# A change to a kernel

A Trainium2 kernel in raw Bass. Each change is traced through the code before it is run; then its result is given, and at the end why.

## The inputs

From the reference program:

~~~python
kernel_name = 'mk_xattn_ffn_d4_seqx_r8_d3de52'
~~~

The reference program's inputs, by name, type and shape:

~~~text
x: float32 [8, 128, 512]
ctx_4096: float32 [8, 128, 512]
pos_BxS2: int32 [8, 128]
mask_Bx1x4096_ff1: float32 [8, 1, 512]
mask_BxSxS2_ik0: int32 [8, 128, 128]
L0_xattn_Wq: float32 [64, 128]
L0_xattn_bq: float32 [64]
L0_xattn_Wk: float32 [64, 128]
L0_xattn_bk: float32 [64]
L0_xattn_Wv: float32 [64, 128]
L0_xattn_bv: float32 [64]
L0_xattn_Wo: float32 [128, 64]
L0_xattn_bo: float32 [128]
L0_ffn_A: float32 [8, 16, 512]
L0_ffn_B: float32 [8, 512, 16]
L0_ffn_Wr: float32 [8, 512]
L0_ffn_br: float32 [8]
L1_xattn_conv_w: float32 [1, 2, 7]
L1_xattn_bn_gamma: float32 [1]
L1_xattn_bn_beta: float32 [1]
L1_ffn_W_base: float32 [512, 512]
L1_ffn_b_base: float32 [512]
L1_ffn_W_router: float32 [8, 512]
L1_ffn_lora_A: float32 [8, 16, 512]
L1_ffn_lora_B: float32 [8, 512, 16]
L2_xattn_Wq: float32 [512, 512]
L2_xattn_Wk: float32 [512, 128]
L2_xattn_Wv: float32 [512, 128]
L2_xattn_Wo: float32 [512, 512]
L2_ffn_W_gate: float32 [1376, 512]
L2_ffn_W_up: float32 [1376, 512]
L2_ffn_W_down: float32 [512, 1376]
L3_xattn_Wq: float32 [512, 4096]
L3_xattn_Wk: float32 [512, 1024]
L3_xattn_Wv: float32 [512, 1024]
L3_xattn_Wo: float32 [4096, 512]
L3_ffn_up: float32 [16, 32, 128]
L3_ffn_down: float32 [16, 128, 32]
L3_ffn_perm: int32 [512]
~~~

## The kernel

This version passes the check below. Parts that the changes do not touch are left out, as marked.

~~~python
from contextlib import ExitStack
import concourse.bass as bass
from concourse import mybir
from concourse.alu_op_type import AluOpType as ALU
import numpy as np
F32 = mybir.dt.float32
F32R = mybir.dt.float32r
BF16 = mybir.dt.bfloat16
I32 = mybir.dt.int32
ACT = mybir.ActivationFunctionType
AX = mybir.AxisListType
P = 128
B = 8
D = 512
KT = D // P
TOK = B * P
HALF = TOK // 2
F2 = 1376
FT = [P] * (F2 // P) + [F2 % P]
FGROUPS = [range(0, 4), range(4, 8), range(8, 11)]
RING, STAGE = 10, 5
N_CRUCIAL = 76
N_REST = P - N_CRUCIAL
ROUNDS = 7
DUMMY, TAKEN = 3.0e38, -3.4028234663852886e38
BIG = 1.0e9
EPS = 1e-5
U_L0F = 0
U_L1F = U_L0F + 2
U_L2X = U_L1F + 6
U_L2F = U_L2X + 19
U_L3X = U_L2F + 3 * len(FT)
U_L3F = U_L3X + 80
N_UNITS = U_L3F + 2
C_RA, C_RM, C_EXT, C_ONE = range(4)
C_IOTA = 4
N_CON = C_IOTA + KT
# ... lines 38 to 41 left out
def constants():
    p = np.arange(P)
    con = np.zeros((P, N_CON), np.float32)
    hi = p % 2 == 0
    con[:, C_RA], con[:, C_RM] = np.where(hi, 1, -1), np.where(hi, 0, 1)
    con[:, C_EXT] = p + 192
    con[:, C_ONE] = p % 32 == 24
    for k in range(KT):
        con[:, C_IOTA + k] = p + P * k
    t = np.arange(512, dtype=np.float32)[:, None]
    inv = (1.0 / np.float32(10000.0) ** (np.arange(0, P, 2, dtype=np.float32) / np.float32(P))).astype(np.float32)
    ang = np.concatenate([t * inv, t * inv], 1).astype(np.float32)
    sin = np.sin(ang)
    sin[:, :64] *= -1
    tabs = np.stack([np.cos(ang), sin]).astype(np.float32).reshape(2, KT, P, P)
    rep = np.zeros((P, 8, P), np.float32)
    e = np.arange(8)
    for i in range(4):
        which, half = i // 2, i % 2
        for h in range(4):
            row = 64 * which + 8 * (4 * half + h)
            for part, places in enumerate((((0, 16), (8,)), ((0, 8), (16,)))[which]):
                for at in places:
                    rep[row + e, 2 * i + part, 32 * h + at + e] = 1
    r = np.arange(32) % 16
    pick4 = np.zeros((32, 4, P), np.float32)
    block4 = np.zeros((32, 4, P), np.float32)
    pick4[np.arange(32), r // 4] = -1
    block4[np.arange(32), r % 4] = 1
    place = np.zeros((B, B, P), np.float32)
    for b in range(B):
        place[b, b, 24::32] = 1
    rep = np.concatenate([rep.reshape(P, 8 * P), np.zeros((P, 8 * P), np.float32)], 1)
    rep[:32, 8 * P:8 * P + 512] = pick4.reshape(32, 512)
    return {"rep": rep, "block4": block4, "place": place, "con": con, "ident": np.eye(P, dtype=np.float32), "tabs": tabs,
            "iota": np.broadcast_to(np.arange(512, dtype=np.float32), (P, 512)).copy()}
def lay_out(i):
    c = np.ascontiguousarray
    def tiles(w):
        return w.reshape(KT, P, -1).transpose(1, 0, 2).reshape(P, -1)
    def lora(a):
        return a.reshape(P, -1)
    units = [tiles(lora(i["L0_ffn_A"]).T), i["L0_ffn_B"].transpose(0, 2, 1).reshape(P, D)]
# ... lines 85 to 87 left out
    wq = i["L2_xattn_Wq"].reshape(D, 2, 4, 4, 16).transpose(0, 1, 3, 2, 4)
    wq = np.repeat(wq[:, :, :, :, None], 2, 4).reshape(D, 2, 4, P)
    wo = i["L2_xattn_Wo"].reshape(2, 4, 4, 16, D).transpose(0, 2, 1, 3, 4)
    wo = np.concatenate([wo, np.zeros_like(wo)], 3).reshape(2, 4, P, D)
    wk = np.repeat(i["L2_xattn_Wk"].reshape(D, 2, 4, 1, 16), 2, 3).reshape(D, 2, P)
    for s in range(2):
        q = [tiles(wq[:, s, r]) for r in range(4)]
        units += q + [tiles(wk[:, s]), tiles(i["L2_xattn_Wv"])] if s == 0 else [tiles(wk[:, s])] + q
        units += [wo[s, r] for r in range(4)]
# ... lines 97 to 130 left out
X_BEFORE = [B * n for n in (0, 1, 2, 3, 4, 6, 9, 17)]
# ... lines 132 to 135 left out
XD_CX = B * 4
XD_L2X = B * 4
XD_L2F = B * 6
XD_L3X = B * 9
XD_L3F = B * 17
XD_END = B * 18
# ... lines 142 to 145 left out
LN_L2X = (4, 2)
LN_L2F = (5, 3)
# ... lines 148 to 150 left out
    def __init__(self, step):
        self.step, self.next = step, 0
    def upto(self, n):
        while self.next < min(n, N_UNITS):
            self.step(self.next)
            self.next += 1
def program(nc, d, out):
    with ExitStack() as ctx:
        def sem(name):
            return ctx.enter_context(nc.semaphore(name))
        def sb(name, shape, dt=F32, where=ctx):
            return where.enter_context(nc.sbuf_tensor(name, shape, dt))
        bank = [ctx.enter_context(nc.psum_tensor(f"bank{i}", [P, 512], F32)) for i in range(8)]
        X = sb("X", [P, B, D])
# ... lines 165 to 167 left out
        probs = sb("probs", [P, 3, 512])
        probsT = sb("probsT", [P, 3, 512])
        nbias = sb("nbias", [P, 4, 4])
        psums = sb("psums", [P, 4, 4])
        rsums = sb("rsums", [P, 4, 4])
        xn = sb("xn", [P, 4, D])
        ident = sb("ident", [P, P])
        con = sb("con", [P, N_CON])
# ... lines 176 to 237 left out
        er = ExitStack()
        tabs = sb("tabs", [P, 2, KT, P], F32, er)
        pos_i = sb("pos_i", [P, TOK], I32, er)
        hot = sb("hot", [P, KT, TOK], F32, er)
# ... lines 242 to 251 left out
        ef.close()
# ... lines 253 to 265 left out
        er.close()
        eA.close()
        eB = ExitStack()
        xTh_b = sb("xTh_b", [P, KT, TOK], F32R, eB)
        xTl_b = sb("xTl_b", [P, KT, TOK], F32R, eB)
        cx = ExitStack()
        cTh = sb("cTh", [P, KT, TOK], F32R, cx)
        cTl = sb("cTl", [P, KT, TOK], F32R, cx)
        e2 = ExitStack()
        q2 = sb("q2", [P, 4, TOK], F32, e2)
        k2 = sb("k2", [P, TOK], F32, e2)
        v2 = sb("v2", [P, B, 8, 32], F32, e2)
        onT_h = sb("onT_h", [P, 2, 512], F32R, e2)
        onT_l = sb("onT_l", [P, 2, 512], F32R, e2)
# ... lines 280 to 286 left out
        e3 = ExitStack()
# ... lines 288 to 295 left out
        e3.close()
# ... lines 297 to 310 left out
        ctx_n = stage[:, 3:5, :]
# ... lines 312 to 315 left out
        def f32(ap):
            return ap.bitcast(F32)
# ... lines 318 to 333 left out
        v_chain = sem("v_chain")
        p_chain = sem("p_chain")
        ln_st, ln_mv, ln_rstd, ln_xn, ln_t, ln_hi, ln_lo = [sem(f"ln_{n}") for n in ("st", "mv", "rstd", "xn", "t", "hi", "lo")]
        ln_ve = sem("ln_ve")
        x_done = sem("x_done")
        chains = {}
        def link(eng, chain, ins):
            chains[chain.name] = chains.get(chain.name, 0) + 1
            ins.then_inc(chain, 1)
            eng.wait_ge(chain, chains[chain.name])
        owed = [0]
        def mm3(out_ap, wh, wl, mh, ml, start, stop):
            ins = nc.tensor.matmul(out_ap, wh, mh, start=start, stop=False)
            if owed[0]:
                ins.then_inc(w_used, owed[0])
                owed[0] = 0
            nc.tensor.matmul(out_ap, wh, ml, start=False, stop=False)
            return nc.tensor.matmul(out_ap, wl, mh, start=False, stop=stop)
        def place_of(u):
            return (u + 8) % RING
        def slot(u):
            return ring_h[:, place_of(u), :], ring_l[:, place_of(u), :]
        def col(k, parts=slice(None)):
            return con[parts, k:k + 1]
        def ln_step(v, n_ln, b):
            if 1 <= b <= B:
                if X_BEFORE[n_ln]:
                    v.wait_ge(x_done, X_BEFORE[n_ln] - B + b)
                nc.vector.bn_stats(stats[:, b - 1, :], X[:, b - 1, :]).then_inc(ln_st, 1)
            if b >= 2:
                v.wait_ge(ln_st, B * n_ln + b - 1)
                nc.vector.bn_aggr(mv[:, b - 2, :], stats[:, b - 2, :]).then_inc(ln_mv, 1)
        def ln_pool(g, n_ln):
            for b in range(B + 1):
                if b < B:
                    g.wait_ge(ln_mv, B * n_ln + b + 1)
                    nc.gpsimd.tensor_scalar(vare[:, b:b + 1], mv[:, b, 1:2], EPS, 1.0, ALU.add, ALU.mult).then_inc(ln_ve, 1)
                if b >= 1:
                    g.wait_ge(ln_ve, B * n_ln + b)
                    nc.gpsimd.tensor_tensor(rstd[:, b - 1:b], vare[:, b - 1:b], mhalf[:, b - 1:b], ALU.pow).then_inc(ln_rstd, 1)
# ... lines 374 to 377 left out
        def by_tile(ap):
            return ap.rearrange("p (k t) -> p k t", k=KT)
        def ln_dve(v, n_ln, n, th, tl):
            def low_half(b):
                v.wait_ge(ln_hi, B * n + b + 1)
                cut = slice(b * P, (b + 1) * P)
                nc.vector.tensor_tensor(tl[:, :, cut], by_tile(bank[6 + b % 2][:]),
                                        f32(th[:, :, cut]), ALU.subtract).then_inc(ln_lo, 1)
            for b in range(B):
                if b >= 4:
                    v.wait_ge(ln_t, B * n + b - 3)
                ln_norm(v, n_ln, b, xn[:, b % 4, :]).then_inc(ln_xn, 1)
                if b >= 2:
                    low_half(b - 2)
            low_half(B - 2)
            low_half(B - 1)
        def ln_pe(t, n):
            for b in range(B):
                t.wait_ge(ln_xn, B * n + b + 1)
                if b >= 2:
                    t.wait_ge(ln_lo, B * n + b - 1)
                for k in range(KT):
                    ins = nc.tensor.transpose(bank[6 + b % 2][:, k * P:(k + 1) * P],
                                              xn[:, b % 4, k * P:(k + 1) * P], ident[:, :])
                ins.then_inc(ln_t, 1)
        def ln_act(a, n, th):
            for b in range(B):
                a.wait_ge(ln_t, B * n + b + 1)
                nc.scalar.activation(th[:, :, b * P:(b + 1) * P], by_tile(bank[6 + b % 2][:]),
                                     ACT.Copy).then_inc(ln_hi, 1)
# ... lines 408 to 460 left out
        f_tl = sem("f_tl")
        f_y = sem("f_y")
        def router_act(a, i):
            a.wait_ge(f_mx, i + 1)
            nc.scalar.activation(sc[:, 0, :, :], lg[:, :, 0:8], ACT.Exp).then_inc(f_e, 1)
            for j in range(2):
                a.wait_ge(f_t, 2 * i + j + 1)
                nc.scalar.activation(lowT_h[:, j * 512:(j + 1) * 512], bank[4 + j][:], ACT.Copy).then_inc(f_th, 1)
# ... lines 469 to 568 left out
        c_lo = sem("c_lo")
        def chunk(k):
            return (probs, probsT)[k % 2][:, 0:2, :].rearrange("p a f -> p (a f)")
        a2_pj = sem("a2_pj")
        a2_pf = sem("a2_pf")
        a2_one = sem("a2_one")
        a2_s = sem("a2_s")
        a2_mx = sem("a2_mx")
        a2_e = sem("a2_e")
        a2_t = sem("a2_t")
        a2_pt = sem("a2_pt")
        a2_pv = sem("a2_pv")
        a2_rc = sem("a2_rc")
        a2_pn = sem("a2_pn")
        a2_oh = sem("a2_oh")
        a2_ol = sem("a2_ol")
        a2_y = sem("a2_y")
        def pj2(s, j):
            return 12 + j if s else (j - 2) % 12 if j < 10 and j >= 2 else 8 + (j if j < 2 else j - 8)
        def unit2(s, kind, r=0):
            return U_L2X + ({"q": 0, "k": 4, "v": 5, "o": 6} if s == 0 else {"k": 10, "q": 11, "o": 15})[kind] + r
# ... lines 590 to 627 left out
        def _(sp):
# ... lines 629 to 679 left out
            if XD_CX:
                sp.wait_ge(x_done, B)
            for k in range(KT):
                if k == 2:
                    load.upto(U_L2X + 10)
# ... lines 685 to 702 left out
        def _(g):
# ... lines 704 to 739 left out
            lo.upto(U_L2X + 4)
            lo.upto(U_L2X + 4)
            ln_pool(g, LN_L2X[0])
            lo.upto(U_L2X + 10)
# ... lines 744 to 747 left out
            lo.upto(U_L2X + 12)
            for n in range(64):
                g.wait_ge(a2_rc, n + 1)
                pb = by_tile(xn[:, n % 4, :])
                nc.gpsimd.tensor_tensor(pb, pb, rsums[:, n % 4, :].unsqueeze(2).to_broadcast((P, 4, P)), ALU.mult).then_inc(a2_pn, 1)
                if n == 31:
                    lo.upto(U_L2X + 16)
                elif n == 32:
                    lo.upto(U_L2X + 20)
                elif n % 32 >= 16 and n % 4 == 0:
                    lo.upto(U_L2X + 12 + n // 32 * 8 + (n % 32 - 12) // 4)
            lo.upto(U_L2X + 25)
# ... lines 760 to 788 left out
        def _(a):
# ... lines 790 to 905 left out
            router_act(a, 1)
            hi.upto(U_L2X + 4)
            def context_hi(k):
                if XD_CX:
                    a.wait_ge(x_done, XD_CX)
                a.wait_ge(s_ctxT[k % 2], 16 * (k // 2 + 1))
                nc.scalar.activation(cTh[:, k, :], chunk(k), ACT.Copy).then_inc(c_hi, 1)
            def copied2(s, j):
                i = pj2(s, j)
                a.wait_ge(a2_pj, i + 1)
                half = j if j < 2 else (j - 2) // 4
                c = slice(half * HALF, (half + 1) * HALF)
                if j < 2:
                    nc.scalar.activation(k2[:, c], bank[6 + i % 2][:], ACT.Copy).then_inc(a2_pf, 1)
                else:
                    nc.scalar.activation(q2[:, (j - 2) % 4, c], bank[6 + i % 2][:], ACT.Copy, scale=-0.25).then_inc(a2_pf, 1)
            hi.upto(U_L2X + 4)
            for s in range(2):
                if s == 0:
                    ln_act(a, LN_L2X[1], xTh_b)
                    for j in range(2, 10):
                        copied2(0, j)
                        if j == 2:
                            hi.upto(U_L2X + 10)
                        if j < 2 + KT:
                            context_hi(j - 2)
                    copied2(0, 0)
                    copied2(0, 1)
                    a.wait_ge(a2_one, 1)
                    for half in range(2):
                        a.wait_ge(a2_pj, 11 + half)
                        nc.scalar.activation(v2[:, 4 * half:4 * half + 4, :, 0:16],
                                             bank[6 + half][:].rearrange("p (b h e) -> p b h e", b=4, h=8), ACT.Copy).then_inc(a2_pf, 1)
                    hi.upto(U_L2X + 12)
                else:
                    for j in range(2):
                        copied2(s, j)
                    hi.upto(U_L2X + 20)
                    for j in range(2, 10):
                        copied2(s, j)
                for l in range(37):
                    n = 32 * s + l
                    m = n - 3
                    if 3 <= l < 35:
                        a.wait_ge(a2_t, m + 1)
                        if m >= 3:
                            a.wait_ge(a2_pv, m - 2)
                        nc.scalar.activation(probsT[:, m % 3, :], bank[3 + m % 2][:], ACT.Copy).then_inc(a2_pt, 1)
                    if l < 32:
                        a.wait_ge(a2_mx, n + 1)
                        if n >= 4:
                            a.wait_ge(a2_t, n - 3)
                        for r in range(4):
                            c = slice(r * P, (r + 1) * P)
                            ins = nc.scalar.activation(xn[:, n % 4, c], bank[n % 3][:, c], ACT.Exp,
                                                       bias=nbias[:, n % 4, r:r + 1], scale=-1.0,
                                                       accum_out=psums[:, n % 4, r:r + 1])
                        ins.then_inc(a2_e, 1)
                    if l >= 8 and l % 4 == 0:
                        m = 8 * s + (l - 8) // 4
                        a.wait_ge(a2_pv, 4 * m + 4)
                        if m >= 2:
                            a.wait_ge(a2_y, m - 1)
                        nc.scalar.activation(onT_h[:, m % 2, :], bank[5 + m % 2][:], ACT.Copy).then_inc(a2_oh, 1)
                    if l >= 16 and l % 4 == 0 and l < 32:
                        hi.upto(U_L2X + 12 + 8 * s + (l - 12) // 4)
                hi.upto(U_L2X + (16 if s == 0 else 25))
            def high2(n, group, i):
                a.wait_ge(g_h, n + 1)
                if i:
                    a.wait_ge(g_y, B * i)
                f, half = n // 2 - group[0], n % 2
                nc.scalar.activation(hid_h[:, f, half * HALF:(half + 1) * HALF], hid[:, n % 2, :], ACT.Copy).then_inc(g_hh, 1)
# ... lines 979 to 1060 left out
        def _(v):
# ... lines 1062 to 1081 left out
            def tiles_of(k):
                return range(k // ROUNDS * 4, k // ROUNDS * 4 + 4)
# ... lines 1084 to 1241 left out
            nc.vector.memset(v2[:, :, :, :], 0.0).then_inc(a2_one, 1)
            ln_dve(v, *LN_L2X, xTh_b, xTl_b)
            for s in range(2):
                for l in range(42):
                    n = 32 * s + l
                    if 10 <= l < 39 and l % 4 == 2:
                        b = (l - 10) // 4
                        v.wait_ge(a2_y, 8 * s + b + 1)
                        if s:
                            v.wait_ge(x_done, XD_L2X + B)
                        nc.vector.tensor_tensor(X[:, b, :], X[:, b, :], bank[7][:], ALU.add).then_inc(x_done, 1)
                        if s:
                            ln_step(v, LN_L2F[0], b)
                    if 1 <= l < 33:
                        m = n - 1
                        v.wait_ge(a2_e, m + 1)
                        if m >= 4:
                            v.wait_ge(a2_pn, m - 3)
                        nc.vector.reciprocal(rsums[:, m % 4, :], psums[:, m % 4, :]).then_inc(a2_rc, 1)
                    if l < 32:
                        v.wait_ge(a2_s, n + 1)
                        nc.vector.tensor_reduce(nbias[:, n % 4, :], by_tile(bank[n % 3][:]), AX.X, ALU.min).then_inc(a2_mx, 1)
                    if 9 <= l < 38 and l % 4 == 1:
                        m = 8 * s + (l - 9) // 4
                        v.wait_ge(a2_oh, m + 1)
                        nc.vector.tensor_tensor(onT_l[:, m % 2, :], bank[5 + m % 2][:], f32(onT_h[:, m % 2, :]),
                                                ALU.subtract).then_inc(a2_ol, 1)
            ln_step(v, LN_L2F[0], B)
            ln_step(v, LN_L2F[0], B + 1)
            def low2(n, group):
                v.wait_ge(g_hh, n + 1)
                f, half = n // 2 - group[0], n % 2
                c = slice(half * HALF, (half + 1) * HALF)
                nc.vector.tensor_tensor(hid_l[:, f, c], hid[:, n % 2, :], f32(hid_h[:, f, c]), ALU.subtract).then_inc(g_hl, 1)
# ... lines 1276 to 1396 left out
        def _(t):
            used = [0]
            def unit(u):
                t.wait_ge(w_lo, u + 1)
                return slot(u)
# ... lines 1402 to 1588 left out
            def piece2(i, uh, ul, th, tl, half):
                if i >= 2:
                    t.wait_ge(a2_pf, i - 1)
                for k in range(KT):
                    kc, c = slice(k * P, (k + 1) * P), slice(half * HALF, (half + 1) * HALF)
                    ins = mm3(bank[6 + i % 2][:], uh[:, kc], ul[:, kc], th[:, k, c], tl[:, k, c], k == 0, k == KT - 1)
                ins.then_inc(a2_pj, 1)
            def queries2(s):
                for half in range(2):
                    for r in range(4):
                        uh, ul = unit(unit2(s, "q", r))
                        piece2(pj2(s, 2 + 4 * half + r), uh, ul, xTh_b, xTl_b, half)
                owed[0] += 4
            def keys2(s):
                uh, ul = unit(unit2(s, "k"))
                for half in range(2):
                    piece2(pj2(s, half), uh, ul, cTh, cTl, half)
                owed[0] += 1
            for s in range(2):
                if s == 0:
                    ln_pe(t, LN_L2X[1])
                    t.wait_ge(ln_lo, B * (LN_L2X[1] + 1))
                    queries2(0)
                    t.wait_ge(c_lo, KT)
                    keys2(0)
                    uh, ul = unit(unit2(0, "v"))
                    for half in range(2):
                        t.wait_ge(a2_pf, 9 + half)
                        for b in range(4 * half, 4 * half + 4):
                            o, c = bank[6 + half][:, b % 4 * P:(b % 4 + 1) * P], slice(b * P, (b + 1) * P)
                            for k in range(KT):
                                kc = slice(k * P, (k + 1) * P)
                                ins = mm3(o, cTh[:, k, c], cTl[:, k, c], uh[:, kc], ul[:, kc], k == 0, k == KT - 1)
                        ins.then_inc(a2_pj, 1)
                    owed[0] += 1
                else:
                    t.wait_ge(x_done, XD_L2X + B)
                    keys2(1)
                    queries2(1)
                t.wait_ge(a2_pf, 12 if s == 0 else 22)
                for l in range(41):
                    n = 32 * s + l
                    if l < 32:
                        b, gr = l // 4, slice(32 * (l % 4), 32 * (l % 4) + 16)
                        c = slice(b * P, (b + 1) * P)
                        if n >= 3:
                            t.wait_ge(a2_e, n - 2)
                        for r in range(4):
                            ins = nc.tensor.matmul(bank[n % 3][:, r * P:(r + 1) * P], q2[gr, r, c], k2[gr, c], start=True, stop=True)
                        ins.then_inc(a2_s, 1)
                    m = n - 3
                    if 3 <= l < 35:
                        t.wait_ge(a2_pn, m + 1)
                        if m >= 2:
                            t.wait_ge(a2_pt, m - 1)
                        for r in range(4):
                            c = slice(r * P, (r + 1) * P)
                            ins = nc.tensor.transpose(bank[3 + m % 2][:, c], xn[:, m % 4, c], ident[:, :])
                        ins.then_inc(a2_t, 1)
                    m = n - 4
                    if 4 <= l < 36:
                        t.wait_ge(a2_pt, m + 1)
                        o = m // 4
                        if m % 4 == 0 and o >= 2:
                            t.wait_ge(a2_ol, o - 1)
                        gr = 32 * (m % 4)
                        nc.tensor.matmul(bank[5 + o % 2][gr:gr + 32, :], v2[:, o % 8, 4 * s + m % 4, :], probsT[:, m % 3, :],
                                         start=True, stop=True, tile_position=(0, gr)).then_inc(a2_pv, 1)
                    if l >= 9 and l % 4 == 1:
                        m = 8 * s + (l - 9) // 4
                        t.wait_ge(a2_ol, m + 1)
                        if m % 8:
                            t.wait_ge(x_done, XD_L2X + m)
                        for r in range(4):
                            c = slice(r * P, (r + 1) * P)
                            uh, ul = unit(unit2(s, "o", r))
                            ins = mm3(bank[7][:], onT_h[:, m % 2, c], onT_l[:, m % 2, c], uh, ul, r == 0, r == 3)
                        ins.then_inc(a2_y, 1)
                owed[0] += 4
# ... lines 1668 to 1822 left out
def kernel(**inputs):
# ... lines 1824 to 1829 left out
    for name, a in lay_out({k: _np.asarray(v) for k, v in inputs.items()}).items():
        arrays[f"in_{name}_dram"] = a
        d[name] = nc.dram_tensor(f"in_{name}_dram", a.shape, _mybir.dt.from_np(a.dtype), kind="ExternalInput").ap()
    out = nc.dram_tensor("out_0_dram", (B, P, D), _mybir.dt.float32, kind="ExternalOutput").ap()
# ... lines 1834 to 1837 left out
~~~

## The check

Each version is built for the chip and then run in the instruction-level simulator with its race detector on. The run must end, and the outputs must be finite and agree with the reference within bounds. A version can fail by a data race, a semaphore race, a deadlock, NaN or inf, wrong values, a read of memory that it has not written, or a refusal by the build. The simulator fills memory that was never written with NaN and refuses most reads of bytes that still belong to an earlier tile. The race detector takes semaphore waits and drains, with what follows from them, as order. Queue order serves between TensorE's matmuls and transposes, except in the row-tile case below; on another engine it does not order a compute instruction's write after an earlier compute instruction's read, whatever the distance. It also counts as data races, when nothing orders them, two engines on one PSUM bank and 32-partition quadrant, reads included; two matmuls from different row tiles of one tiling mode into one bank and quadrant; and two Pool instructions in which different Q7 cores both read or both write the same 16 partitions, the cores being counted from each operand's start partition. A wait on an engine's compute instruction covers its earlier compute instructions. Most reads of SBUF or PSUM bytes last written under another tensor's name are refused, padding included.

## Change 1, to the kernel above

~~~diff
--- before.py
+++ after.py
@@ -28,13 +28,14 @@
 U_L0F = 0
 U_L1F = U_L0F + 2
 U_L2X = U_L1F + 6
-U_L2F = U_L2X + 19
+U_L2F = U_L2X + 10
 U_L3X = U_L2F + 3 * len(FT)
 U_L3F = U_L3X + 80
 N_UNITS = U_L3F + 2
 C_RA, C_RM, C_EXT, C_ONE = range(4)
 C_IOTA = 4
-N_CON = C_IOTA + KT
+C_BLK = C_IOTA + KT
+N_CON = C_BLK + 8
 W0QK, W0V, W0O = 0, 128, 192
 N_W0 = 320
 B0V, B0F, N_B0 = 128, 192, 704
@@ -48,6 +49,8 @@
     con[:, C_ONE] = p % 32 == 24
     for k in range(KT):
         con[:, C_IOTA + k] = p + P * k
+    for h in range(8):
+        con[:, C_BLK + h] = p // 16 == h
     t = np.arange(512, dtype=np.float32)[:, None]
     inv = (1.0 / np.float32(10000.0) ** (np.arange(0, P, 2, dtype=np.float32) / np.float32(P))).astype(np.float32)
     ang = np.concatenate([t * inv, t * inv], 1).astype(np.float32)
@@ -85,15 +88,10 @@
     wb = i["L1_ffn_W_base"].T
     units += [tiles(lora(i["L1_ffn_lora_A"]).T)] + [wb[k * P:(k + 1) * P] for k in range(KT)]
     units += [i["L1_ffn_lora_B"].transpose(0, 2, 1).reshape(P, D)]
-    wq = i["L2_xattn_Wq"].reshape(D, 2, 4, 4, 16).transpose(0, 1, 3, 2, 4)
-    wq = np.repeat(wq[:, :, :, :, None], 2, 4).reshape(D, 2, 4, P)
-    wo = i["L2_xattn_Wo"].reshape(2, 4, 4, 16, D).transpose(0, 2, 1, 3, 4)
-    wo = np.concatenate([wo, np.zeros_like(wo)], 3).reshape(2, 4, P, D)
-    wk = np.repeat(i["L2_xattn_Wk"].reshape(D, 2, 4, 1, 16), 2, 3).reshape(D, 2, P)
-    for s in range(2):
-        q = [tiles(wq[:, s, r]) for r in range(4)]
-        units += q + [tiles(wk[:, s]), tiles(i["L2_xattn_Wv"])] if s == 0 else [tiles(wk[:, s])] + q
-        units += [wo[s, r] for r in range(4)]
+    wq = i["L2_xattn_Wq"].reshape(D, 8, 4, 16)
+    units += [tiles(i["L2_xattn_Wk"]), tiles(i["L2_xattn_Wv"])] + [tiles(wq[:, :, r]) for r in range(4)]
+    wo = i["L2_xattn_Wo"].reshape(2, 4, 2, 32, D).transpose(0, 2, 1, 3, 4).reshape(4, P, D)
+    units += [wo[j] for j in range(4)]
     zeros = np.zeros((D, P - FT[-1]), np.float32)
     gate, up, down = i["L2_ffn_W_gate"].T, i["L2_ffn_W_up"].T, i["L2_ffn_W_down"].T
     gate, up = np.concatenate([gate, zeros], 1), np.concatenate([up, zeros], 1)
@@ -128,17 +126,17 @@
     }
     out.update(constants())
     return {k: c(v) for k, v in out.items()}
-X_BEFORE = [B * n for n in (0, 1, 2, 3, 4, 6, 9, 17)]
+X_BEFORE = [B * n for n in (0, 1, 2, 3, 4, 5, 8, 16)]
 XD_L0A = B * 0
 XD_L0F = B * 1
 XD_L1X = B * 2
 XD_L1F = B * 3
-XD_CX = B * 4
+XD_CX = B * 3
 XD_L2X = B * 4
-XD_L2F = B * 6
-XD_L3X = B * 9
-XD_L3F = B * 17
-XD_END = B * 18
+XD_L2F = B * 5
+XD_L3X = B * 8
+XD_L3F = B * 16
+XD_END = B * 17
 LN_L0A = (0, 0)
 LN_L0F = (1, 0)
 LN_L1X = (2, 1)
@@ -235,10 +233,6 @@
         ea.close()
         e0.close()
         g0h, g0l, upd = xnh, xnl, pvs
-        er = ExitStack()
-        tabs = sb("tabs", [P, 2, KT, P], F32, er)
-        pos_i = sb("pos_i", [P, TOK], I32, er)
-        hot = sb("hot", [P, KT, TOK], F32, er)
         ef = ExitStack()
         xTh_a = sb("xTh_a", [P, KT, TOK], F32R, ef)
         xTl_a = sb("xTl_a", [P, KT, TOK], F32R, ef)
@@ -249,6 +243,11 @@
         rt = sb("rt", [P, 4, B], F32, ef)
         sc = sb("sc", [P, 2, B, 8], F32, ef)
         t8 = sb("t8", [P, B, 8], F32, ef)
+        er = ExitStack()
+        tabs = sb("tabs", [P, 2, KT, P], F32, er)
+        pos_i = sb("pos_i", [P, TOK], I32, er)
+        hot = sb("hot", [P, KT, TOK], F32, er)
+        er.close()
         ef.close()
         ex = ExitStack()
         xnf = sb("xnf", [P, B, D], F32, ex)
@@ -263,20 +262,23 @@
         tmpx = sb("tmpx", [P, 2, 512], F32, ex)
         ones_f = sb("ones_f", [P, P], F32, ex)
         ex.close()
-        er.close()
         eA.close()
         eB = ExitStack()
         xTh_b = sb("xTh_b", [P, KT, TOK], F32R, eB)
-        xTl_b = sb("xTl_b", [P, KT, TOK], F32R, eB)
+        el = ExitStack()
+        xTl_b = sb("xTl_b", [P, KT, TOK], F32R, el)
+        el.close()
+        v2 = sb("v2", [P, B, 8, 48], F32, eB)
+        kh2 = sb("kh2", [P, TOK], F32R, eB)
         cx = ExitStack()
-        cTh = sb("cTh", [P, KT, TOK], F32R, cx)
-        cTl = sb("cTl", [P, KT, TOK], F32R, cx)
         e2 = ExitStack()
-        q2 = sb("q2", [P, 4, TOK], F32, e2)
-        k2 = sb("k2", [P, TOK], F32, e2)
-        v2 = sb("v2", [P, B, 8, 32], F32, e2)
-        onT_h = sb("onT_h", [P, 2, 512], F32R, e2)
-        onT_l = sb("onT_l", [P, 2, 512], F32R, e2)
+        qh = sb("qh", [P, 4, TOK], F32R, e2)
+        ql = sb("ql", [P, 4, TOK], F32R, e2)
+        on2 = sb("on2", [P, 2, 256], F32, e2)
+        onT_h = sb("onT_h", [P, 2, 256], F32R, e2)
+        onT_l = sb("onT_l", [P, 2, 256], F32R, e2)
+        one2 = sb("one2", [P, 48], F32, e2)
+        rs2 = sb("rs2", [P, 256], F32, e2)
         e2.close()
         eg = ExitStack()
         silu = sb("silu", [P, 2, 512], F32, eg)
@@ -293,6 +295,8 @@
         o3l = sb("o3l", [P, 2, 512], F32R, e3)
         mask3 = sb("mask3", [P, B, P], I32, e3)
         big = sb("big", [P, P], F32, e3)
+        cTh = sb("cTh", [P, KT, TOK], F32R, e3)
+        cTl = sb("cTl", [P, KT, TOK], F32R, e3)
         e3.close()
         cx.close()
         e4 = ExitStack()
@@ -308,6 +312,9 @@
         e4.close()
         eB.close()
         t2h, t2l = xTh_b, xTl_b
+        kbh = xTh_b[:, 0:2, :].rearrange("r a (h j) -> r a h j", h=8)
+        kbl = xTh_b[:, 2:4, :].rearrange("r a (h j) -> r a h j", h=8)
+        kl2 = (probs[:, 2, :], probsT[:, 2, :])
         ctx_n = stage[:, 3:5, :]
         q0b = ring_h[:, 0:8, :].rearrange("r (a p) (h j) -> r a p h j", a=2, h=4)
         k0b = ring_l[:, 0:8, :].rearrange("r (a p) (h j) -> r a p h j", a=2, h=4)
@@ -391,7 +398,7 @@
                     low_half(b - 2)
             low_half(B - 2)
             low_half(B - 1)
-        def ln_pe(t, n):
+        def ln_pe(t, n, then=None):
             for b in range(B):
                 t.wait_ge(ln_xn, B * n + b + 1)
                 if b >= 2:
@@ -400,6 +407,8 @@
                     ins = nc.tensor.transpose(bank[6 + b % 2][:, k * P:(k + 1) * P],
                                               xn[:, b % 4, k * P:(k + 1) * P], ident[:, :])
                 ins.then_inc(ln_t, 1)
+                if then:
+                    then(b)
         def ln_act(a, n, th):
             for b in range(B):
                 a.wait_ge(ln_t, B * n + b + 1)
@@ -570,23 +579,25 @@
         def chunk(k):
             return (probs, probsT)[k % 2][:, 0:2, :].rearrange("p a f -> p (a f)")
         a2_pj = sem("a2_pj")
-        a2_pf = sem("a2_pf")
-        a2_one = sem("a2_one")
+        a2_qh = sem("a2_qh")
+        a2_ql = sem("a2_ql")
+        a2_z = sem("a2_z")
+        a2_kb = sem("a2_kb")
         a2_s = sem("a2_s")
-        a2_mx = sem("a2_mx")
+        a2_sb = sem("a2_sb")
+        a2_t = sem("a2_t")
         a2_e = sem("a2_e")
-        a2_t = sem("a2_t")
-        a2_pt = sem("a2_pt")
         a2_pv = sem("a2_pv")
-        a2_rc = sem("a2_rc")
-        a2_pn = sem("a2_pn")
+        a2_on = sem("a2_on")
         a2_oh = sem("a2_oh")
         a2_ol = sem("a2_ol")
         a2_y = sem("a2_y")
-        def pj2(s, j):
-            return 12 + j if s else (j - 2) % 12 if j < 10 and j >= 2 else 8 + (j if j < 2 else j - 8)
-        def unit2(s, kind, r=0):
-            return U_L2X + ({"q": 0, "k": 4, "v": 5, "o": 6} if s == 0 else {"k": 10, "q": 11, "o": 15})[kind] + r
+        HEAD = (0, 2, 1, 3)
+        N2 = 64
+        def pair2(j):
+            return (probs, probsT)[j % 2]
+        def cols2(b):
+            return slice(b * P, (b + 1) * P)
         g_p = sem("g_p")
         g_s = sem("g_s")
         g_h = sem("g_h")
@@ -677,11 +688,8 @@
             nc.sync.dma_start(tabs[:, :, :, :], d["tabs"].rearrange("a k p j -> p a k j")).then_inc(s_tab, 16)
             load.upto(U_L1F + 6)
             load.upto(U_L2X + 4)
-            if XD_CX:
-                sp.wait_ge(x_done, B)
+            sp.wait_ge(x_done, XD_CX)
             for k in range(KT):
-                if k == 2:
-                    load.upto(U_L2X + 10)
                 if k >= 2:
                     sp.wait_ge(c_lo, k - 1)
                 nc.sync.dma_start(chunk(k), d["contextT"][k]).then_inc(s_ctxT[k % 2], 16)
@@ -737,26 +745,40 @@
             link(g, p_chain, nc.gpsimd.tensor_scalar(zs[:, 4, :], zs[:, 3, :], EPS, 1.0, ALU.add, ALU.mult))
             nc.gpsimd.tensor_tensor(zs[:, 5, :], zs[:, 4, :], mhalf[:, 0:2], ALU.pow).then_inc(x_rs, 1)
             ln_pool(g, LN_L1F[0])
-            lo.upto(U_L2X + 4)
-            lo.upto(U_L2X + 4)
-            ln_pool(g, LN_L2X[0])
-            lo.upto(U_L2X + 10)
+            lo.upto(U_L1F + 6)
             for k in range(KT):
                 g.wait_ge(c_hi, k + 1)
                 g.wait_ge(s_ctxT[k % 2], 16 * (k // 2 + 1))
                 nc.gpsimd.tensor_tensor(cTl[:, k, :], chunk(k), f32(cTh[:, k, :]), ALU.subtract).then_inc(c_lo, 1)
-            lo.upto(U_L2X + 12)
-            for n in range(64):
-                g.wait_ge(a2_rc, n + 1)
-                pb = by_tile(xn[:, n % 4, :])
-                nc.gpsimd.tensor_tensor(pb, pb, rsums[:, n % 4, :].unsqueeze(2).to_broadcast((P, 4, P)), ALU.mult).then_inc(a2_pn, 1)
-                if n == 31:
-                    lo.upto(U_L2X + 16)
-                elif n == 32:
-                    lo.upto(U_L2X + 20)
-                elif n % 32 >= 16 and n % 4 == 0:
-                    lo.upto(U_L2X + 12 + n // 32 * 8 + (n % 32 - 12) // 4)
-            lo.upto(U_L2X + 25)
+            lo.upto(U_L2X + 4)
+            lo.upto(U_L2X + 5)
+            ln_pool(g, LN_L2X[0])
+            lo.upto(U_L2X + 10)
+            g.wait_ge(a2_pj, 8)
+            link(g, p_chain, nc.gpsimd.memset(one2[:, :], 0.0))
+            nc.gpsimd.memset(one2[:, 16:32], 1.0)
+            nc.gpsimd.memset(v2[:, :, :, 0:16], 0.0)
+            nc.gpsimd.memset(v2[:, :, :, 32:48], 0.0).then_inc(a2_z, 1)
+            def blocks2(gr):
+                b, s = gr // 2, gr % 2
+                g.wait_ge(a2_ql, 9 + b // 4)
+                if gr >= 4:
+                    g.wait_ge(a2_s, 4 * (gr - 4) + 4)
+                by = con[:, C_BLK + 4 * s:C_BLK + 4 * s + 4].unsqueeze(2).to_broadcast((P, 4, P))
+                hi_rows = f32(kh2)[:, cols2(b)].unsqueeze(1).to_broadcast((P, 4, P))
+                lo_rows = kl2[b // 4][:, b % 4 * P:(b % 4 + 1) * P].unsqueeze(1).to_broadcast((P, 4, P))
+                nc.gpsimd.tensor_tensor(kbh[:, b % 2, 4 * s:4 * s + 4, :], hi_rows, by, ALU.mult)
+                nc.gpsimd.tensor_tensor(kbl[:, b % 2, 4 * s:4 * s + 4, :], lo_rows, by, ALU.mult).then_inc(a2_kb, 1)
+            for gr in range(4):
+                blocks2(gr)
+            for gr in range(16):
+                if gr + 4 < 16:
+                    blocks2(gr + 4)
+                g.wait_ge(a2_oh, gr + 1)
+                nc.gpsimd.tensor_tensor(onT_l[:, gr % 2, :], on2[:, gr % 2, :], f32(onT_h[:, gr % 2, :]),
+                                        ALU.subtract).then_inc(a2_ol, 1)
+                if 4 <= gr < 10:
+                    lo.upto(U_L2F + gr - 3)
             ln_pool(g, LN_L2F[0])
             lo.upto(U_L3X)
             lo.upto(U_L3X + 6)
@@ -903,73 +925,42 @@
             nc.scalar.activation(zz[:, :, :], z[:, :, :], ACT.Exp, scale=-1.0).then_inc(x_e, 1)
             hi.upto(U_L1F + 6)
             ln_act(a, LN_L1F[1], xTh_a)
-            router_act(a, 1)
-            hi.upto(U_L2X + 4)
             def context_hi(k):
-                if XD_CX:
-                    a.wait_ge(x_done, XD_CX)
+                a.wait_ge(x_done, XD_CX)
                 a.wait_ge(s_ctxT[k % 2], 16 * (k // 2 + 1))
                 nc.scalar.activation(cTh[:, k, :], chunk(k), ACT.Copy).then_inc(c_hi, 1)
-            def copied2(s, j):
-                i = pj2(s, j)
+            for k in range(KT):
+                context_hi(k)
+            router_act(a, 1)
+            hi.upto(U_L2X + 5)
+            hi.upto(U_L2X + 10)
+            ln_act(a, LN_L2X[1], xTh_b)
+            for i in range(8):
                 a.wait_ge(a2_pj, i + 1)
-                half = j if j < 2 else (j - 2) // 4
-                c = slice(half * HALF, (half + 1) * HALF)
-                if j < 2:
-                    nc.scalar.activation(k2[:, c], bank[6 + i % 2][:], ACT.Copy).then_inc(a2_pf, 1)
-                else:
-                    nc.scalar.activation(q2[:, (j - 2) % 4, c], bank[6 + i % 2][:], ACT.Copy, scale=-0.25).then_inc(a2_pf, 1)
-            hi.upto(U_L2X + 4)
-            for s in range(2):
-                if s == 0:
-                    ln_act(a, LN_L2X[1], xTh_b)
-                    for j in range(2, 10):
-                        copied2(0, j)
-                        if j == 2:
-                            hi.upto(U_L2X + 10)
-                        if j < 2 + KT:
-                            context_hi(j - 2)
-                    copied2(0, 0)
-                    copied2(0, 1)
-                    a.wait_ge(a2_one, 1)
-                    for half in range(2):
-                        a.wait_ge(a2_pj, 11 + half)
-                        nc.scalar.activation(v2[:, 4 * half:4 * half + 4, :, 0:16],
-                                             bank[6 + half][:].rearrange("p (b h e) -> p b h e", b=4, h=8), ACT.Copy).then_inc(a2_pf, 1)
-                    hi.upto(U_L2X + 12)
-                else:
-                    for j in range(2):
-                        copied2(s, j)
-                    hi.upto(U_L2X + 20)
-                    for j in range(2, 10):
-                        copied2(s, j)
-                for l in range(37):
-                    n = 32 * s + l
-                    m = n - 3
-                    if 3 <= l < 35:
-                        a.wait_ge(a2_t, m + 1)
-                        if m >= 3:
-                            a.wait_ge(a2_pv, m - 2)
-                        nc.scalar.activation(probsT[:, m % 3, :], bank[3 + m % 2][:], ACT.Copy).then_inc(a2_pt, 1)
-                    if l < 32:
-                        a.wait_ge(a2_mx, n + 1)
-                        if n >= 4:
-                            a.wait_ge(a2_t, n - 3)
-                        for r in range(4):
-                            c = slice(r * P, (r + 1) * P)
-                            ins = nc.scalar.activation(xn[:, n % 4, c], bank[n % 3][:, c], ACT.Exp,
-                                                       bias=nbias[:, n % 4, r:r + 1], scale=-1.0,
-                                                       accum_out=psums[:, n % 4, r:r + 1])
-                        ins.then_inc(a2_e, 1)
-                    if l >= 8 and l % 4 == 0:
-                        m = 8 * s + (l - 8) // 4
-                        a.wait_ge(a2_pv, 4 * m + 4)
-                        if m >= 2:
-                            a.wait_ge(a2_y, m - 1)
-                        nc.scalar.activation(onT_h[:, m % 2, :], bank[5 + m % 2][:], ACT.Copy).then_inc(a2_oh, 1)
-                    if l >= 16 and l % 4 == 0 and l < 32:
-                        hi.upto(U_L2X + 12 + 8 * s + (l - 12) // 4)
-                hi.upto(U_L2X + (16 if s == 0 else 25))
+                c = slice(i // 4 * HALF, (i // 4 + 1) * HALF)
+                nc.scalar.activation(qh[:, i % 4, c], bank[i % 2][:], ACT.Copy, scale=-0.25).then_inc(a2_qh, 1)
+            for half in range(2):
+                nc.scalar.activation(kh2[:, half * HALF:(half + 1) * HALF], bank[4 + half][:], ACT.Copy).then_inc(a2_qh, 1)
+            a.wait_ge(a2_z, 1)
+            for half in range(2):
+                nc.scalar.activation(v2[:, 4 * half:4 * half + 4, :, 16:32],
+                                     bank[2 + half][:].rearrange("p (b h e) -> p b h e", b=4, h=8), ACT.Copy).then_inc(a2_qh, 1)
+            for l in range(2, N2 + 6):
+                m = l - 2
+                if m < N2:
+                    j = m // 2
+                    a.wait_ge(a2_t, m + 1)
+                    if j >= 2:
+                        a.wait_ge(a2_pv, j - 1)
+                    nc.scalar.activation(pair2(j)[:, m % 2, :], bank[2 + m % 2][:], ACT.Exp, scale=-1.0).then_inc(a2_e, 1)
+                if l >= 8 and l % 4 == 0:
+                    gr = l // 4 - 2
+                    a.wait_ge(a2_on, gr + 1)
+                    if gr >= 2:
+                        a.wait_ge(a2_y, gr - 1)
+                    nc.scalar.activation(onT_h[:, gr % 2, :], on2[:, gr % 2, :], ACT.Copy).then_inc(a2_oh, 1)
+                    if 4 <= gr < 10:
+                        hi.upto(U_L2F + gr - 3)
             def high2(n, group, i):
                 a.wait_ge(g_h, n + 1)
                 if i:
@@ -1239,33 +1230,42 @@
             ln_step(v, LN_L1F[0], B + 1)
             ln_dve(v, *LN_L1F, xTh_a, xTl_a)
             router_dve(v, 1, LN_L2X[0])
-            nc.vector.memset(v2[:, :, :, :], 0.0).then_inc(a2_one, 1)
             ln_dve(v, *LN_L2X, xTh_b, xTl_b)
-            for s in range(2):
-                for l in range(42):
-                    n = 32 * s + l
-                    if 10 <= l < 39 and l % 4 == 2:
-                        b = (l - 10) // 4
-                        v.wait_ge(a2_y, 8 * s + b + 1)
-                        if s:
-                            v.wait_ge(x_done, XD_L2X + B)
-                        nc.vector.tensor_tensor(X[:, b, :], X[:, b, :], bank[7][:], ALU.add).then_inc(x_done, 1)
-                        if s:
-                            ln_step(v, LN_L2F[0], b)
-                    if 1 <= l < 33:
-                        m = n - 1
-                        v.wait_ge(a2_e, m + 1)
-                        if m >= 4:
-                            v.wait_ge(a2_pn, m - 3)
-                        nc.vector.reciprocal(rsums[:, m % 4, :], psums[:, m % 4, :]).then_inc(a2_rc, 1)
-                    if l < 32:
-                        v.wait_ge(a2_s, n + 1)
-                        nc.vector.tensor_reduce(nbias[:, n % 4, :], by_tile(bank[n % 3][:]), AX.X, ALU.min).then_inc(a2_mx, 1)
-                    if 9 <= l < 38 and l % 4 == 1:
-                        m = 8 * s + (l - 9) // 4
-                        v.wait_ge(a2_oh, m + 1)
-                        nc.vector.tensor_tensor(onT_l[:, m % 2, :], bank[5 + m % 2][:], f32(onT_h[:, m % 2, :]),
-                                                ALU.subtract).then_inc(a2_ol, 1)
+            for i in range(8):
+                v.wait_ge(a2_qh, i + 1)
+                c = slice(i // 4 * HALF, (i // 4 + 1) * HALF)
+                nc.vector.scalar_tensor_tensor(ql[:, i % 4, c], bank[i % 2][:], -0.25, f32(qh[:, i % 4, c]),
+                                               ALU.mult, ALU.subtract).then_inc(a2_ql, 1)
+            for half in range(2):
+                v.wait_ge(a2_qh, 9 + half)
+                nc.vector.tensor_tensor(kl2[half], bank[4 + half][:], f32(kh2[:, half * HALF:(half + 1) * HALF]),
+                                        ALU.subtract).then_inc(a2_ql, 1)
+            def logits2(n):
+                v.wait_ge(a2_s, n + 1)
+                rows4 = by_tile(bank[n % 2][:])
+                link(v, v_chain, nc.vector.tensor_reduce(nbias[:, n % 4, :], rows4, AX.X, ALU.min))
+                if n >= 4:
+                    v.wait_ge(a2_t, n - 3)
+                nc.vector.tensor_tensor(by_tile(xn[:, n % 4, :]), rows4, nbias[:, n % 4, :].unsqueeze(2).to_broadcast((P, 4, P)),
+                                        ALU.subtract).then_inc(a2_sb, 1)
+            for l in range(N2 + 12):
+                if l < N2:
+                    logits2(l)
+                if l >= 7 and l % 4 == 3:
+                    gr = l // 4 - 1
+                    if gr < 16:
+                        v.wait_ge(a2_pv, 2 * gr + 2)
+                        if gr >= 2:
+                            v.wait_ge(a2_ol, gr - 1)
+                        link(v, v_chain, nc.vector.reciprocal(rs2[:, :], bank[4 + gr % 2][:, 256:512]))
+                        nc.vector.tensor_tensor(on2[:, gr % 2, :], bank[4 + gr % 2][:, 0:256], rs2[:, :],
+                                                ALU.mult).then_inc(a2_on, 1)
+                if l >= 14 and l % 8 == 6:
+                    b = (l - 14) // 8
+                    if b < B:
+                        v.wait_ge(a2_y, 2 * b + 2)
+                        nc.vector.tensor_tensor(X[:, b, :], X[:, b, :], bank[6 + b % 2][:], ALU.add).then_inc(x_done, 1)
+                        ln_step(v, LN_L2F[0], b)
             ln_step(v, LN_L2F[0], B)
             ln_step(v, LN_L2F[0], B + 1)
             def low2(n, group):
@@ -1586,85 +1586,95 @@
                 c = slice(b * P, (b + 1) * P)
                 mm3(bank[b % 4][:], lowT_h[:, c], lowT_l[:, c], bh, bl, False, True).then_inc(f_y, 1)
             owed[0] += 5
-            def piece2(i, uh, ul, th, tl, half):
-                if i >= 2:
-                    t.wait_ge(a2_pf, i - 1)
+            t.wait_ge(c_lo, KT)
+            t.wait_ge(f_tl, 4)
+            uh, ul = unit(U_L2X)
+            for half in range(2):
                 for k in range(KT):
                     kc, c = slice(k * P, (k + 1) * P), slice(half * HALF, (half + 1) * HALF)
-                    ins = mm3(bank[6 + i % 2][:], uh[:, kc], ul[:, kc], th[:, k, c], tl[:, k, c], k == 0, k == KT - 1)
+                    ins = mm3(bank[4 + half][:], uh[:, kc], ul[:, kc], cTh[:, k, c], cTl[:, k, c], k == 0, k == KT - 1)
+            owed[0] += 1
+            uh, ul = unit(U_L2X + 1)
+            for half in range(2):
+                t.wait_ge(x_done, XD_L2X - 1 + half)
+                for b in range(4 * half, 4 * half + 4):
+                    o, c = bank[2 + half][:, b % 4 * P:(b % 4 + 1) * P], slice(b * P, (b + 1) * P)
+                    for k in range(KT):
+                        kc = slice(k * P, (k + 1) * P)
+                        ins = mm3(o, cTh[:, k, c], cTl[:, k, c], uh[:, kc], ul[:, kc], k == 0, k == KT - 1)
+            owed[0] += 1
+            def queries2(i):
+                t.wait_ge(ln_lo, B * LN_L2X[1] + 4 * (i // 4) + 4)
+                if i >= 2:
+                    t.wait_ge(a2_ql, i - 1)
+                uh, ul = unit(U_L2X + 2 + i % 4)
+                for k in range(KT):
+                    kc, c = slice(k * P, (k + 1) * P), slice(i // 4 * HALF, (i // 4 + 1) * HALF)
+                    ins = mm3(bank[i % 2][:], uh[:, kc], ul[:, kc], xTh_b[:, k, c], xTl_b[:, k, c], k == 0, k == KT - 1)
                 ins.then_inc(a2_pj, 1)
-            def queries2(s):
-                for half in range(2):
-                    for r in range(4):
-                        uh, ul = unit(unit2(s, "q", r))
-                        piece2(pj2(s, 2 + 4 * half + r), uh, ul, xTh_b, xTl_b, half)
-                owed[0] += 4
-            def keys2(s):
-                uh, ul = unit(unit2(s, "k"))
-                for half in range(2):
-                    piece2(pj2(s, half), uh, ul, cTh, cTl, half)
-                owed[0] += 1
-            for s in range(2):
-                if s == 0:
-                    ln_pe(t, LN_L2X[1])
-                    t.wait_ge(ln_lo, B * (LN_L2X[1] + 1))
-                    queries2(0)
-                    t.wait_ge(c_lo, KT)
-                    keys2(0)
-                    uh, ul = unit(unit2(0, "v"))
-                    for half in range(2):
-                        t.wait_ge(a2_pf, 9 + half)
-                        for b in range(4 * half, 4 * half + 4):
-                            o, c = bank[6 + half][:, b % 4 * P:(b % 4 + 1) * P], slice(b * P, (b + 1) * P)
-                            for k in range(KT):
-                                kc = slice(k * P, (k + 1) * P)
-                                ins = mm3(o, cTh[:, k, c], cTl[:, k, c], uh[:, kc], ul[:, kc], k == 0, k == KT - 1)
-                        ins.then_inc(a2_pj, 1)
-                    owed[0] += 1
+            ln_pe(t, LN_L2X[1], lambda b: queries2(0) if b == 5 else None)
+            for i in range(1, 8):
+                queries2(i)
+            owed[0] += 4
+            def scores2(n):
+                gr, r = n // 4, HEAD[n % 4]
+                b, s = gr // 2, gr % 2
+                if n % 4 == 0:
+                    t.wait_ge(a2_kb, gr + 1)
+                if n == 0:
+                    t.wait_ge(a2_ql, 8)
+                if n >= 2:
+                    t.wait_ge(a2_sb, n - 1)
+                mm3(bank[n % 2][:], qh[:, r, cols2(b)], ql[:, r, cols2(b)], kbh[:, b % 2, 4 * s:4 * s + 4, :],
+                    kbl[:, b % 2, 4 * s:4 * s + 4, :], True, True).then_inc(a2_s, 1)
+            def turned2(m):
+                t.wait_ge(a2_sb, m + 1)
+                if m >= 2:
+                    t.wait_ge(a2_e, m - 1)
                 else:
-                    t.wait_ge(x_done, XD_L2X + B)
-                    keys2(1)
-                    queries2(1)
-                t.wait_ge(a2_pf, 12 if s == 0 else 22)
-                for l in range(41):
-                    n = 32 * s + l
-                    if l < 32:
-                        b, gr = l // 4, slice(32 * (l % 4), 32 * (l % 4) + 16)
-                        c = slice(b * P, (b + 1) * P)
-                        if n >= 3:
-                            t.wait_ge(a2_e, n - 2)
-                        for r in range(4):
-                            ins = nc.tensor.matmul(bank[n % 3][:, r * P:(r + 1) * P], q2[gr, r, c], k2[gr, c], start=True, stop=True)
-                        ins.then_inc(a2_s, 1)
-                    m = n - 3
-                    if 3 <= l < 35:
-                        t.wait_ge(a2_pn, m + 1)
-                        if m >= 2:
-                            t.wait_ge(a2_pt, m - 1)
-                        for r in range(4):
-                            c = slice(r * P, (r + 1) * P)
-                            ins = nc.tensor.transpose(bank[3 + m % 2][:, c], xn[:, m % 4, c], ident[:, :])
-                        ins.then_inc(a2_t, 1)
-                    m = n - 4
-                    if 4 <= l < 36:
-                        t.wait_ge(a2_pt, m + 1)
-                        o = m // 4
-                        if m % 4 == 0 and o >= 2:
-                            t.wait_ge(a2_ol, o - 1)
-                        gr = 32 * (m % 4)
-                        nc.tensor.matmul(bank[5 + o % 2][gr:gr + 32, :], v2[:, o % 8, 4 * s + m % 4, :], probsT[:, m % 3, :],
-                                         start=True, stop=True, tile_position=(0, gr)).then_inc(a2_pv, 1)
-                    if l >= 9 and l % 4 == 1:
-                        m = 8 * s + (l - 9) // 4
-                        t.wait_ge(a2_ol, m + 1)
-                        if m % 8:
-                            t.wait_ge(x_done, XD_L2X + m)
-                        for r in range(4):
-                            c = slice(r * P, (r + 1) * P)
-                            uh, ul = unit(unit2(s, "o", r))
-                            ins = mm3(bank[7][:], onT_h[:, m % 2, c], onT_l[:, m % 2, c], uh, ul, r == 0, r == 3)
-                        ins.then_inc(a2_y, 1)
-                owed[0] += 4
+                    t.wait_ge(a2_qh, 12)
+                for h in range(4):
+                    c = slice(h * P, (h + 1) * P)
+                    ins = nc.tensor.transpose(bank[2 + m % 2][:, c], xn[:, m % 4, c], ident[:, :])
+                ins.then_inc(a2_t, 1)
+            def outputs2(j):
+                gr, odd = j // 2, j % 2
+                b, s = gr // 2, gr % 2
+                t.wait_ge(a2_e, 2 * j + 2)
+                if not odd:
+                    if gr >= 2:
+                        t.wait_ge(a2_on, gr - 1)
+                    else:
+                        t.wait_ge(a2_ql, 10)
+                at = 0 if odd else 16
+                for part in range(2):
+                    for h in range(4):
+                        w = one2[:, at:at + 32] if part else v2[:, b, 4 * s + h, at:at + 32]
+                        o = bank[4 + gr % 2][32 * h:32 * h + 32, 256 * part:256 * part + 256].rearrange("p (a i) -> p a i", a=2)
+                        ins = nc.tensor.matmul(o, w, pair2(j)[:, 0:2, h * P:(h + 1) * P], start=not odd and not part, stop=bool(odd and part),
+                                               tile_position=(0, 32 * h))
+                ins.then_inc(a2_pv, 1)
+            def projected2(gr, a):
+                b, s = gr // 2, gr % 2
+                if a == 0:
+                    t.wait_ge(a2_ol, gr + 1)
+                    if s == 0 and b >= 2:
+                        t.wait_ge(x_done, XD_L2X + b - 1)
+                c = slice(a * P, (a + 1) * P)
+                uh, ul = unit(U_L2X + 6 + 2 * s + a)
+                ins = mm3(bank[6 + b % 2][:], onT_h[:, gr % 2, c], onT_l[:, gr % 2, c], uh, ul, s == 0 and a == 0, s == 1 and a == 1)
+                if a == 1:
+                    ins.then_inc(a2_y, 1)
+            for l in range(N2 + 6):
+                if l < N2:
+                    scores2(l)
+                if 2 <= l < N2 + 2:
+                    turned2(l - 2)
+                if l >= 4 and l % 2 == 0 and l < N2 + 4:
+                    outputs2((l - 4) // 2)
+                if l >= 8 and l % 4 < 2:
+                    projected2(l // 4 - 2, l % 4)
+            owed[0] += 4
             ln_pe(t, LN_L2F[1])
             t.wait_ge(ln_lo, B * (LN_L2F[1] + 1))
             u = U_L2F
~~~

### Trace

1. Hunks in order.
- `U_L2F = U_L2X + 10` (was 19). New `C_BLK`, eight mask columns `p // 16 == h`.
- Weight units: K, V, four q, four wo.
- `X_BEFORE` and the `XD_` values drop by 8 from L2F on; `XD_CX` becomes 24.
- `er` moves above the `ef` buffers. `v2`, `kh2` take `xTl_b`'s bytes. `cTh`, `cTl` go to the end of `e3`. New `qh`, `ql`, `on2`, `one2`, `rs2`; `onT_*` are resized.
- `kbh`, `kbl` lie in `xTh_b`; `kl2` lies in `probs`/`probsT` row 2. `ln_pe` gains `then`.
- SP, Pool, ACT, DVE and PE get a new L2 attention: banks 0-1 scores, 2-3 transposes, 4-5 outputs and sums, 6-7 projection.

2. Constants. U_L1F=2, U_L2X=8, U_L2F=18. L2X adds X once per batch: x_done goes 32 to 40. `X_BEFORE[5]`=40, `XD_L2F`=40; L3X 64, L3F 128, END 136 keep the old differences. Consistent.

3. Layout. `v2` is 8·8·48·4 = 12288 bytes, `kh2` 4096, together 16384 = `xTl_b`. Is `xTl_b` still being read when they are written? Pool does `g.wait_ge(a2_pj, 8)` before the memsets, and ACT has waited for a2_pj 8 before `kh2`. All queries are then complete. The L2F `low_half` rewrites `xTl_b` under its own name after ln_hi, ln_t and hence PE's last read. `kbh` writes also follow a2_pj 8.

4. The moved `er` and `cTh` regions depend on sizes and on the users of `tabs` and `hot`, which are left out (rope, partly left out). On the printed side, `cTh` is written after x_done 24, and `qh` is written only after a2_pj 1, behind the K and V matmuls on PE. No printed conflict.

5. Ring and deadlock before attention. SP loads to 12 (units 8..11), which needs the stages of units 3..6; by the end of Pool's `lo.upto(U_L1F + 6)` unit 7 is covered. Then chunks: SP waits for x_done 24, ACT gives c_hi before `router_act`, Pool gives c_lo. ACT `hi.upto(13)` fills units to 12, then `hi.upto(18)` needs unit 7 released. The `owed` 5 rides on the first K matmul, which waits for c_lo 4, f_tl 4 and w_lo 9. Pool's `lo.upto(12)` and `(13)` come before `ln_pool`, so w_lo 9 has arrived by then and stage 12 is freed for load 17. No cycle. The bodies of lo_step and hi_step are left out.

6. K and V banks. K uses 4-5 after `t.wait_ge(f_tl, 4)`, two per layer. V half 0 uses bank 2 after x_done 31 (b=6 read it), half 1 bank 3 after 32 (b=7). Neither has its own increment; ACT reads both after a2_pj 8, and a wait on a later PE instruction covers them. Closed.

7. Queries. `queries2(0)` after b=5 waits for ln_lo 16+4=20; DVE gives it in its own b=5 trip. Bank i%2 is reused after a2_ql i-1. i=4 waits for ln_lo 24. `ql` = -0.25·bank − `qh`: one PSUM and one SBUF input, legal.

8. Zero and ones. `link` orders the two `one2` memsets. a2_z follows all of them, ACT waits for it before v2 16:32, and PE waits for a2_qh 12 before the first transpose. Every column of 0:48 is written.

9. Blocks. gr 0..3 fill slots (b%2, s); gr+4 waits for a2_s 4gr+4. a2_ql 9 or 10 covers `kl2` and, through a2_qh, `kh2`. Scores of group g wait for a2_kb g+1.

10. Is the head order wrong? HEAD gives r=0,2 for even j and 1,3 for odd. `at = 0 if odd else 16`: even takes columns 16:48 (v, zeros), rows 0:16; odd takes 0:32, rows 16:32. So block a holds r=2a then 2a+1. `wo` reshaped (2,4,2,32,D) and transposed has rows h, then 32 of pair a: the same. The q and K columns are both 16·kv+e, matching `p // 16 == h`.

11. Sign. Scores are −qk/4, min taken, difference ≥ 0, Exp with scale −1 is ≤ 1, and the sum is at least 1.

12. Accumulation bits. In bank 4+gr%2, `start` is set only for part 0 on even j; per quadrant that clears the whole bank, and part 1 overwrites cleared bits. Odd j adds to both. All four positions are (0, 32h), one row tile. Projection starts only at s=0, a=0.

13. Loop by hand. n=0: a2_kb 1, a2_ql 8. n=2: a2_sb 1. PE l=4: `outputs2(0)` waits for a2_e 2 and a2_ql 10; ACT's exp 1 needs a2_t 2 from PE l=3. DVE l=7: a2_s 8, a2_pv 2 (PE l=6). PE l=8 turns m=6, then `projected2(0,0)` waits for a2_ol 1, from Pool, from a2_oh 1; ACT at l=8 needs a2_t 7, already given. Middle, gr=5: on at DVE l=27, projection at PE l=28. Last: gr=15 on at DVE l=67, PE 68-69; b=7 at DVE l=70.

14. DVE write after own read: `nbias` slot n is covered by later `v_chain` waits. `rs2`: logits links cover it until l=63. At l=67 no logits lie between, so is the write of `rs2` for gr=15 unordered with the gr=14 multiply? It waits for a2_pv 32. PE issues that at l=66, after `projected2(14,0)` at l=64 waited for a2_ol 15, reached through a2_oh 15 from a2_on 15, the gr=14 multiply. Ordered.

15. Other reuse. `on2`: a2_ol gr-1. `onT_h`: a2_y gr-1; `onT_l` through a2_oh. Pair: a2_pv j-1. xn: a2_t n-3. Bank 4-5: a2_on gr-1. Bank 6-7: at b≥2, x_done 32+b-1, so add b-2 is done. Banks 2-3: a2_e m-1. No two engines share a bank and quadrant unordered.

16. Ring during attention. `upto(U_L2F + gr - 3)` reaches 24, units to 23, needing 14 released: K on V's first matmul, V on the first query, four queries on the first score. wo units 14..17 stay untouched. The SP loads after the chunks are left out.

17. Builder questions: `f32(kh2)` bitcasts a handle rather than a slice, and the scores give a 2-D output with a [4,128] moving operand of equal count 512. The Trainium skill does not say anything against either; no printed line decides.

18. Weighing. No printed fault was found. The riskiest new access is the last `rs2` write, closed by `t.wait_ge(a2_ol, gr + 1)` ahead of a2_pv 32. Residual risk lies in the hidden placement of `tabs`, `hot` and `cTh`, and in the two builder forms. The forecast is a pass.

Verdict before the run: it passes the check (chance of passing: 72 in 100).

### Result

The version passed the check. It also gave the right result on a Trainium2 chip.

## Why change 1 passed

A near version deadlocked:

~~~text
DeadlockException: Deadlock detected!
simulate(): machine quiescent with 26 timeline(s) still parked — deadlock:
  core 0 I-11417: parked on SemWait { wait: SyncWait { sync_type: semaphore, id: 131, ant_name: Some("ln_lo"), wait_mode: sem_ge_imm, wait_value: Some(25), wait_reg: None }, receive_overhead_ns: 29 }
  core 0 I-2573: parked on SemWait { wait: SyncWait { sync_type: semaphore, id: 214, ant_name: Some("a2_on"), wait_mode: sem_ge_imm, wait_value: Some(17), wait_reg: None }, receive_overhead_ns: 4 }
[cut]
~~~

From that version to this one:

~~~diff
--- before.py
+++ after.py
@@ -946,5 +946,5 @@
                 nc.scalar.activation(v2[:, 4 * half:4 * half + 4, :, 16:32],
                                      bank[2 + half][:].rearrange("p (b h e) -> p b h e", b=4, h=8), ACT.Copy).then_inc(a2_qh, 1)
-            for l in range(2, N2 + 10):
+            for l in range(2, N2 + 6):
                 m = l - 2
                 if m < N2:
~~~

The new attention has fixed counts: 16 groups, so `a2_on` is raised 16 times, because DVE guards its increment with `if gr < 16:`. ACT's copy into `onT_h` has no such guard. It runs whenever `l >= 8 and l % 4 == 0`, with `gr = l // 4 - 2`, and waits `a.wait_ge(a2_on, gr + 1)`.

Only the loop bound limits it. With `range(2, N2 + 6)` l ends at 69, the last such trip is l = 68, gr = 15, and the wait is for 16, which DVE gives in its l = 67 trip.

The near version ran to `N2 + 10`, so l = 72 was reached: gr = 16, a wait for `a2_on` 17. That is the parked instruction in the message. ACT then never goes on to the next layer norm's copies. The other printed wait, `ln_lo` 25, is likely PE in `ln_pe` for `LN_L2F` at b = 2 (8·3 + 2 − 1). DVE's `low_half(0)` would raise it only after `ln_hi` 25, which ACT gives in its b = 0 copy. The ACT call for that norm is left out.

The rule comes from the code and the message: a wait above the total of all increments never ends.

The trace in hindsight. The forecast was right. Step 13 comes nearest to the deciding place: it traces the `a2_on`, `a2_oh`, `a2_ol` chain and gives the last trips of DVE (67, 70) and PE (68-69). It never counts ACT's last trip, l = 68 with gr = 15, which is the very bound the near version breaks. The result settles step 17's two builder forms, and shows no fault from the left-out placement in step 4 or the left-out ring code in steps 5 and 16.

To carry over. When a software-pipelined loop is rewritten across engines, work out each engine's last trip separately. Where one branch has no upper guard, compare its last wait value with the total increments its producer gives.
